# A change to a kernel

A Trainium2 kernel in Tile for eight cores. Each change is traced through the code before it is run; then its result is given, and at the end why.

## The inputs

From the reference program:

~~~python
kernel_name = 'mk_flamingo_gated_d1_seqx_r4_4de3cc'
~~~

The reference program's inputs, by name, type and shape, before any split over the cores:

~~~text
x: bfloat16 [16, 256, 512]
ctx_2048: bfloat16 [16, 256, 512]
g_xattn: bfloat16 [1]
g_ffn: bfloat16 [1]
L0_xattn_Wh: bfloat16 [4, 128, 128]
L0_xattn_wg_w: bfloat16 [512, 512]
L0_xattn_wo_w: bfloat16 [512, 512]
L0_xattn_gn_gamma: bfloat16 [512]
L0_xattn_gn_beta: bfloat16 [512]
L0_ffn_gate_w: bfloat16 [8, 512]
L0_ffn_expert_gate: bfloat16 [8, 352, 512]
L0_ffn_expert_up: bfloat16 [8, 352, 512]
L0_ffn_expert_down: bfloat16 [8, 512, 352]
L0_ffn_shared_gate: bfloat16 [704, 512]
L0_ffn_shared_up: bfloat16 [704, 512]
L0_ffn_shared_down: bfloat16 [512, 704]
~~~

## The kernel

This version passes the check below.

~~~python
import numpy as np
import concourse.bass as bass
from concourse import mybir
F32 = mybir.dt.float32
BF = mybir.dt.bfloat16
ACT = mybir.ActivationFunctionType
OP = mybir.AluOpType
AX = ("core_a", "core_b", "hbm")
X = mybir.AxisListType.X
GROUPS = [list(range(8))]
C = 48
ET = mybir.EngineType
def input_shard_spec():
    return {"x": (None, AX, None)}
def _decay_table():
    H, S = 4, 256
    gam = 1.0 - 2.0 ** (-5.0 - np.arange(H, dtype=np.float64))
    idx = np.arange(S, dtype=np.float64)
    expo = idx[None, :] - idx[:, None]
    D = np.where(expo[None] <= 0, gam[:, None, None] ** np.minimum(expo, 0)[None], 0.0)
    D = D / np.sqrt(D.sum(axis=-1))[:, None, :] / np.sqrt(128.0)
    t = D.reshape(H, 8, 32, 2, 128).transpose(1, 4, 0, 3, 2)
    return np.ascontiguousarray(t.reshape(8, 128, H * 2 * 32)).astype(np.float32)
def _consts():
    c = np.zeros((128, 128 * 3 + C), np.float32)
    c[:, 0:128] = np.eye(128)
    c[:, 128:256] = np.triu(np.ones((128, 128)), 1)
    c[:, 256:384] = 1.0
    c[:, 384:] = np.arange(C)[None, :]
    return c
def kernel(tc, ins, outs):
    nc = tc.nc
    out = outs[0]
    x = ins["x"].rearrange("b s d -> (b s) d")
    ctx = ins["ctx_2048"].rearrange("b s d -> (b s) d")
    eg = ins["L0_ffn_expert_gate"].rearrange("e i h -> (e i) h")
    eu = ins["L0_ffn_expert_up"].rearrange("e i h -> (e i) h")
    ed = ins["L0_ffn_expert_down"].rearrange("e h i -> (e h) i")
    table = nc.inline_tensor(_decay_table(), name="decay_table")
    consts_d = nc.inline_tensor(_consts(), name="small_consts")
    pid = nc.gpsimd.partition_id()
    with tc.sbuf_pool(name="cst", bufs=1) as cst, tc.sbuf_pool(name="wts", bufs=1) as wts, \
            tc.sbuf_pool(name="pha", bufs=1) as pa, tc.psum_pool(name="ps", bufs=2) as ps:
        cons = cst.tile([128, 384 + C], BF, name="cons")
        ident, tri, ones, iota = cons[:, 0:128], cons[:, 128:256], cons[:, 256:384], cons[:, 384:384 + C]
        g2b = cst.tile([128, 2], BF, name="g2b")
        tg = cst.tile([128, 2], F32, name="tg")
        gnv = cst.tile([8, 128], BF, name="gnv")
        gb = cst.tile([128, 8], F32, name="gb")
        gamf, betf = gb[:, 0:4], gb[:, 4:8]
        ones512 = cst.tile([128, 128], BF, name="ones512")
        nc.vector.memset(ones512[:], 1.0 / 512)
        mhalf = cst.tile([128, 4], F32, name="mhalf")
        gw = cst.tile([8, 512], BF, name="gw")
        gwT = cst.tile([128, 4, 8], BF, name="gwT")
        x1 = cst.tile([128, 4, 512], F32, name="x1")
        hT = cst.tile([128, 4, 512], BF, name="hT")
        wgT_p = [wts.tile([128, 4, 704], BF, name=f"wge{e}") for e in range(4)]
        wuT_p = [wts.tile([128, 4, 704], BF, name=f"wue{e}") for e in range(4)]
        wdT_p = [wts.tile([128, 3, 1024], BF, name=f"wde{e}") for e in range(4)]
        wgT_e = [wgT_p[e // 2][:, :, (e % 2) * 352:(e % 2 + 1) * 352] for e in range(8)]
        wuT_e = [wuT_p[e // 2][:, :, (e % 2) * 352:(e % 2 + 1) * 352] for e in range(8)]
        wdT_e = [wdT_p[e // 2][:, :, (e % 2) * 512:(e % 2 + 1) * 512] for e in range(8)]
        wgT_s = wts.tile([128, 4, 704], BF, name="wgs")
        wuT_s = wts.tile([128, 4, 704], BF, name="wus")
        wdT_s = wts.tile([128, 6, 512], BF, name="wds")
        def mi(dt=F32, shape=(128, 512)):
            return ps.tile(list(shape), dt, name="mi", tag="mi", bufs=2)
        xs = pa.tile([128, 4, 512], BF, name="xs")
        Wh = pa.tile([128, 4, 128], BF, name="Wh")
        wg = pa.tile([128, 4, 512], BF, name="wg", tag="wg")
        wo = pa.tile([128, 4, 512], BF, name="wo")
        mask = pa.tile([128, 256], F32, name="mask")
        V = pa.tile([128, 32, 512], BF, name="V", tag="V")
        pct_cm = tc.sbuf_pool(name="pct", bufs=1)
        pct = pct_cm.__enter__()
        pieces = [2, 4, 4, 4, 2]
        cT, owner = [], []
        for i, n in enumerate(pieces):
            t = pct.tile([128, 4, n * 256], BF, name=f"cT{i}")
            cT.append(t)
            owner += [(t, k * 256) for k in range(n)]
        def load_ct(i):
            r0 = sum(pieces[:i]) * 256
            nc.sync.dma_start_transpose(out=cT[i][:], in_=ctx[r0:r0 + pieces[i] * 256, :])
        nc.sync.dma_start(out=xs[:, 0:2, :], in_=x[0:256, :].rearrange("(j p) d -> p j d", p=128))
        nc.sync.dma_start(out=xs[:, 2:4, :], in_=x[256:512, :].rearrange("(j p) d -> p j d", p=128))
        nc.gpsimd.dma_start(out=cons[:], in_=consts_d[:, :])
        nc.sync.dma_start(out=Wh[:], in_=ins["L0_xattn_Wh"].rearrange("h d e -> d h e"))
        load_ct(0)
        nc.gpsimd.dma_start(out=mask[:], in_=table[bass.ds(pid, 1), :, :].rearrange("o p f -> (o p) f"))
        load_ct(1)
        nc.sync.dma_start(out=wg[:], in_=ins["L0_xattn_wg_w"].rearrange("(k p) j -> p k j", p=128))
        load_ct(2)
        load_ct(3)
        load_ct(4)
        nc.sync.dma_start(out=wo[:], in_=ins["L0_xattn_wo_w"].rearrange("(k p) j -> p k j", p=128))
        nc.sync.dma_start_transpose(out=wgT_s[:], in_=ins["L0_ffn_shared_gate"][:, :])
        nc.sync.dma_start_transpose(out=wuT_s[:], in_=ins["L0_ffn_shared_up"][:, :])
        nc.sync.dma_start_transpose(out=wdT_s[:, 0:5, :], in_=ins["L0_ffn_shared_down"][:, 0:640])
        nc.sync.dma_start_transpose(out=wdT_s[:, 5:6, :], in_=ins["L0_ffn_shared_down"][:, 576:704])
        for e in range(4):
            nc.sync.dma_start_transpose(out=wgT_p[e][:], in_=eg[e * 704:(e + 1) * 704, :])
            nc.sync.dma_start_transpose(out=wuT_p[e][:], in_=eu[e * 704:(e + 1) * 704, :])
            nc.sync.dma_start_transpose(out=wdT_p[e][:, 0:2, :], in_=ed[e * 1024:(e + 1) * 1024, 0:256])
            nc.sync.dma_start_transpose(out=wdT_p[e][:, 2:3, :], in_=ed[e * 1024:(e + 1) * 1024, 224:352])
        sched = tc.manual_schedule(engines={ET.PE, ET.DVE, ET.Activation, ET.Pool})
        sched.__enter__()
        warm = cst.tile([128, 1], F32, name="warm")
        nc.vector.memset(warm[:], 0.0)
        nc.scalar.activation(warm[:], warm[:], ACT.Silu)
        nc.scalar.dma_start(out=gnv[0:4, :], in_=ins["L0_xattn_gn_gamma"].rearrange("(k p) -> k p", p=128))
        nc.scalar.dma_start(out=gnv[4:8, :], in_=ins["L0_xattn_gn_beta"].rearrange("(k p) -> k p", p=128))
        nc.scalar.dma_start(out=gw[:], in_=ins["L0_ffn_gate_w"][:, :])
        nc.scalar.dma_start(out=g2b[:, 0:1], in_=ins["g_xattn"].rearrange("(o n) -> o n", o=1).to_broadcast([128, 1]))
        nc.scalar.dma_start(out=g2b[:, 1:2], in_=ins["g_ffn"].rearrange("(o n) -> o n", o=1).to_broadcast([128, 1]))
        nc.vector.memset(mhalf[:], -0.5)
        nc.vector.memset(ones512[:], 1.0 / 512)
        AT = pa.tile([128, 8, 32], BF, name="AT")
        sc = ps.tile([128, 8, 32], F32, name="sc", tag="y", bufs=1)
        def scores(b):
            t, bo = owner[b]
            for h in range(4):
                for tt in range(2):
                    nc.tensor.matmul(sc[:, h * 2 + tt, :], lhsT=t[:, h, bo + tt * 128: bo + tt * 128 + 128],
                                     rhs=qT[:, h, b * 32:(b + 1) * 32], start=(b == 0 and h == 0 and tt == 0), stop=(b == 15),
                                     skip_group_check=True)
        def values(b, act=False):
            t, bo = owner[b]
            for tt in range(2):
                vp = ps.tile([128, 512], F32, name="vp", tag="vg", bufs=3)
                for h in range(4):
                    nc.tensor.matmul(vp[:, h * 128:(h + 1) * 128], lhsT=t[:, h, bo + tt * 128: bo + tt * 128 + 128],
                                     rhs=Wh[:, h, :], start=True, stop=True)
                (nc.vector.tensor_copy if tt and not act else nc.scalar.copy)(V[:, b * 2 + tt, :], vp[:])
        xl = pa.tile([128, 4, 512], BF, name="xl", tag="xlw")
        xlT = pa.tile([128, 4, 512], BF, name="xlT", tag="xlT")
        st = pa.tile([128, 4, 6], F32, name="st")
        mv = pa.tile([128, 4, 2], F32, name="mv")
        rs = pa.tile([128, 4], F32, name="rs")
        whT = pa.tile([128, 4, 128], BF, name="whT")
        Mh = pa.tile([128, 4, 128], BF, name="Mh")
        qT = pa.tile([128, 4, 512], BF, name="qT", tag="qT")
        tp = mi(BF)
        for h in range(4):
            nc.tensor.transpose(tp[:, h * 128:(h + 1) * 128], Wh[:, h, :], ident)
        nc.scalar.copy(whT[:].rearrange("p h e -> p (h e)"), tp[:])
        mp = mi()
        for h in range(4):
            nc.tensor.matmul(mp[:, h * 128:(h + 1) * 128], lhsT=whT[:, h, :], rhs=whT[:, h, :], start=True, stop=True)
        nc.scalar.copy(Mh[:].rearrange("p h e -> p (h e)"), mp[:])
        for j in range(4):
            nc.vector.bn_stats(st[:, j, :], xs[:, j, :])
            nc.vector.bn_aggr(mv[:, j, :], st[:, j, :])
            if j % 2:
                js = slice(j - 1, j + 1)
                nc.vector.tensor_scalar(rs[:, js], mv[:, js, 1], 1e-5, None, OP.add)
                nc.gpsimd.tensor_tensor(rs[:, js], rs[:, js], mhalf[:, js], OP.pow)
        for j in range(4):
            nc.vector.tensor_scalar(xl[:, j, :], xs[:, j, :], mv[:, j, 0:1], rs[:, j:j + 1], OP.subtract, OP.mult)
        values(0)
        for h in range(4):
            tp = mi(BF)
            for j in range(4):
                nc.tensor.transpose(tp[:, j * 128:(j + 1) * 128], xl[:, j, h * 128:(h + 1) * 128], ident)
            (nc.vector.tensor_copy if h % 2 else nc.scalar.copy)(xlT[:, h, :], tp[:])
        values(1)
        for h in range(4):
            qp = mi()
            nc.tensor.matmul(qp[:], lhsT=Mh[:, h, :], rhs=xlT[:, h, :], start=True, stop=True)
            (nc.vector.tensor_copy if h % 2 else nc.scalar.copy)(qT[:, h, :], qp[:])
        for b in range(2, 8):
            values(b)
            scores(b - 2)
        nc.scalar.activation(tg[:], g2b[:], ACT.Tanh)
        scores(6)
        scores(7)
        tp = mi(BF, (128, 40))
        nc.tensor.transpose(tp[:, 0:8], gnv[:], cons[0:8, 0:8])
        for k in range(4):
            nc.tensor.transpose(tp[:, 8 + k * 8:16 + k * 8], gw[:, k * 128:(k + 1) * 128], cons[0:8, 0:8])
        nc.vector.tensor_copy(gb[:], tp[:, 0:8])
        nc.vector.tensor_copy(gwT[:].rearrange("p k e -> p (k e)"), tp[:, 8:40])
        wT = pa.tile([128, 4, 512], BF, name="wT", tag="xlw")
        bW = pa.tile([128, 4, 512], BF, name="bW")
        def gate_w(j):
            wp = mi()
            for k in range(4):
                nc.tensor.matmul(wp[:], lhsT=wg[:, k, j * 128:(j + 1) * 128], rhs=xlT[:, k, :], start=(k == 0), stop=(k == 3))
            wr = pa.tile([128, 512], BF, name="wr", bufs=2)
            nc.scalar.activation(wr[:], wp[:], ACT.Relu)
            return wr
        def gate_scale(j, wr):
            nc.vector.tensor_scalar(wT[:, j, :], wr[:], gamf[:, j:j + 1], None, OP.mult)
            nc.vector.tensor_scalar(bW[:, j, :], wr[:], betf[:, j:j + 1], None, OP.mult)
        gate_scale(0, gate_w(0))
        scores(8)
        scores(9)
        gate_scale(1, gate_w(1))
        for b in range(10, 14):
            scores(b)
        wr2 = gate_w(2)
        wr3 = gate_w(3)
        scores(14)
        scores(15)
        am = pa.tile([128, 256], F32, name="am")
        nc.vector.tensor_tensor(am[:], sc[:].rearrange("p a s -> p (a s)"), mask[:], OP.mult)
        nc.vector.scalar_tensor_tensor(am[:], am[:], -1.0, am[:], OP.mult, OP.max)
        nc.vector.tensor_scalar(AT[:].rearrange("p a s -> p (a s)"), am[:], 1.0, None, OP.max)
        gate_scale(2, wr2)
        gate_scale(3, wr3)
        values(8, True)
        values(9, True)
        base = x1
        def base_mm(j):
            bp = mi() if j < 2 else ps.tile([128, 512], F32, name="bp", tag="oa", bufs=2)
            for k in range(4):
                nc.tensor.matmul(bp[:], lhsT=bW[:, k, j * 128:(j + 1) * 128], rhs=wo[:, k, :], start=(k == 0), stop=(k == 3))
            return bp
        def base_st(j, bp):
            nc.vector.scalar_tensor_tensor(base[:, j, :], bp[:], tg[:, 0:1], xs[:, j, :], OP.mult, OP.add)
        def base_of(j):
            base_st(j, base_mm(j))
        oso = [pa.tile([128, 2, 4, 256], BF, name="oso", tag="qT"), pa.tile([128, 2, 4, 256], BF, name="oso1")]
        def attend(hf):
            Os = oso[hf][:, 0, :, :]
            for hp in range(2):
                oT = ps.tile([128, 2, 256], F32, name="oT", tag="oa", bufs=2)
                for hi in range(2):
                    h = hp * 2 + hi
                    for b in range(8):
                        for tt in range(2):
                            nc.tensor.matmul(oT[:, hi, b * 32:(b + 1) * 32], lhsT=V[:, (hf * 8 + b) * 2 + tt, h * 128:(h + 1) * 128],
                                             rhs=AT[:, h * 2 + tt, :], start=(tt == 0), stop=(tt == 1))
                (nc.vector.tensor_copy if hp and not hf else nc.scalar.copy)(Os[:, hp * 2:hp * 2 + 2, :], oT[:])
        G2 = pa.tile([128, 2, 4, 256], BF, name="G2", tag="wg")
        def center(hf):
            Os, Oq = oso[hf][:, 0, :, :], oso[hf][:, 1, :, :]
            mu = mi(F32, (128, 256))
            for h in range(4):
                nc.tensor.matmul(mu[:], lhsT=ones512[:], rhs=Os[:, h, :], start=(h == 0), stop=(h == 3))
            for hp in range(2):
                hs = slice(hp * 2, hp * 2 + 2)
                nc.vector.tensor_tensor(Os[:, hs, :], Os[:, hs, :], mu[:].rearrange("p (o t) -> p o t", o=1).to_broadcast([128, 2, 256]), OP.subtract)
                nc.scalar.activation(Oq[:, hs, :], Os[:, hs, :], ACT.Square, scale=1.0 / 64.0)
        def center_g(hf):
            cs = slice(hf * 256, hf * 256 + 256)
            for hp in range(2):
                hs = slice(hp * 2, hp * 2 + 2)
                nc.vector.tensor_tensor(G2[:, hf, hs, :], oso[hf][:, 0, hs, :], wT[:, hs, cs], OP.mult)
        gst = [pa.tile([128, 3, 2], F32, name=f"gst{i}") for i in range(2)]
        rs2 = [pa.tile([128, 2], F32, name=f"rs2{i}") for i in range(2)]
        st2 = [pa.tile([128, 2, 6], F32, name=f"st2{i}") for i in range(2)]
        mv2 = [pa.tile([128, 2, 2], F32, name=f"mv2{i}") for i in range(2)]
        def stats(hf):
            Oq = oso[hf][:, 1, :, :]
            sp = mi(F32, (128, 2))
            for j in range(2):
                for h in range(4):
                    nc.tensor.matmul(sp[:, j:j + 1], lhsT=Oq[:, h, j * 128:(j + 1) * 128], rhs=ones[:, 0:1],
                                     start=(h == 0), stop=(h == 3))
            g = gst[hf]
            nc.vector.tensor_scalar(g[:, 0, :], sp[:], 4096.0 / 512, 1e-3, OP.mult, OP.add)
            nc.gpsimd.tensor_tensor(g[:, 1, :], g[:, 0, :], mhalf[:, 0:2], OP.pow)
        def project(hf, j):
            p1 = mi() if hf else ps.tile([128, 512], F32, name="p1", tag="vg", bufs=3)
            for k in range(4):
                nc.tensor.matmul(p1[:], lhsT=G2[:, hf, k, j * 128:(j + 1) * 128], rhs=wo[:, k, :], start=(k == 0), stop=(k == 3))
            return p1
        def residual(hf, j, p1):
            jj = hf * 2 + j
            if j == 0:
                nc.vector.tensor_scalar(gst[hf][:, 2, :], gst[hf][:, 1, :], tg[:, 0:1], None, OP.mult)
            nc.vector.scalar_tensor_tensor(x1[:, jj, :], p1[:], gst[hf][:, 2, j:j + 1], base[:, jj, :], OP.mult, OP.add)
            nc.vector.bn_stats(st2[hf][:, j, :], x1[:, jj, :])
            nc.vector.bn_aggr(mv2[hf][:, j, :], st2[hf][:, j, :])
            nc.vector.tensor_scalar(rs2[hf][:, j:j + 1], mv2[hf][:, j, 1:2], 1e-5, None, OP.add)
            nc.gpsimd.tensor_tensor(rs2[hf][:, j:j + 1], rs2[hf][:, j:j + 1], mhalf[:, 0:1], OP.pow)
        attend(0)
        values(10, True)
        center(0)
        center_g(0)
        base_of(0)
        stats(0)
        p1 = [project(0, 0)]
        bp1 = base_mm(1)
        p1.append(project(0, 1))
        values(11, True)
        values(12, True)
        hh = pa.tile([128, 4, 512], BF, name="hh", tag="xlT")
        def norm2(hf, j):
            jj = hf * 2 + j
            nc.vector.tensor_scalar(hh[:, jj, :], x1[:, jj, :], mv2[hf][:, j, 0:1], rs2[hf][:, j:j + 1], OP.subtract, OP.mult)
        def transpose_hh(hf, j):
            jj = hf * 2 + j
            tp = mi(BF)
            for h in range(4):
                nc.tensor.transpose(tp[:, h * 128:(h + 1) * 128], hh[:, jj, h * 128:(h + 1) * 128], ident)
            nc.vector.tensor_copy(hT[:, :, jj * 128:(jj + 1) * 128], tp[:].rearrange("p (h t) -> p h t", h=4))
        residual(0, 0, p1[0])
        base_st(1, bp1)
        residual(0, 1, p1[1])
        b2 = base_mm(2)
        norm2(0, 0)
        transpose_hh(0, 0)
        values(13, True)
        b3 = base_mm(3)
        norm2(0, 1)
        values(14, True)
        values(15, True)
        transpose_hh(0, 1)
        base_st(2, b2)
        base_st(3, b3)
        pct_cm.__exit__(None, None, None)
        with tc.sbuf_pool(name="pm", bufs=1) as pm:
            cwb = pm.tile([128, 4, 8], BF, name="cwb")
            Ph = [pa.tile([128, 2, 8, C], BF, name="Ph", tag="bW"), None]
            sl = pm.tile([128, 2, 8], F32, name="sl")
            fullest = pm.tile([1, 3], F32, name="fullest")
            fullest_i = pm.tile([1, 1], mybir.dt.int32, name="fullest_i")
            S = {}
            rt = {}
            bc = lambda a: a.to_broadcast([128, 2, 8])
            def logits_mm(hf):
                j0 = hf * 2
                lp = mi(F32, (128, 2, 8))
                for j in range(2):
                    for k in range(4):
                        nc.tensor.matmul(lp[:, j, :], lhsT=hT[:, k, (j0 + j) * 128:(j0 + j + 1) * 128], rhs=gwT[:, k, :], start=(k == 0), stop=(k == 3))
                r = pm.tile([128, 6, 2, 8], F32, name="r", bufs=2)
                lg, tt_, ee, sel, posm, m8 = (r[:, i, :, :] for i in range(6))
                selb = pm.tile([128, 2, 8], BF, name="selb", bufs=2)
                rt[hf] = (lg, tt_, ee, sel, posm, m8, selb)
                nc.vector.tensor_copy(lg, lp[:])
                for j in range(2):
                    nc.vector.max(m8[:, j, :], lg[:, j, :])
                nc.vector.tensor_tensor(sel, lg, bc(m8[:, :, 1:2]), OP.is_ge)
                nc.vector.tensor_copy(selb[:], sel)
                nc.vector.tensor_tensor(lg, lg, bc(m8[:, :, 0:1]), OP.subtract)
                nc.scalar.activation(tt_, lg, ACT.Tanh, scale=0.5)
                nc.vector.tensor_scalar(posm, sel, -1024.0, 1024.0, OP.mult, OP.add)
            def slots(hf):
                lg, tt_, ee, sel, posm, m8, selb = rt[hf]
                pp = mi(F32, (128, 3, 8))
                nc.tensor.matmul(pp[:, 0, :], lhsT=tri, rhs=selb[:, 0, :], start=True, stop=True)
                nc.tensor.matmul(pp[:, 1, :], lhsT=ones, rhs=selb[:, 0, :], start=True, stop=False)
                nc.tensor.matmul(pp[:, 1, :], lhsT=tri, rhs=selb[:, 1, :], start=False, stop=True)
                for j in range(2):
                    nc.tensor.matmul(pp[:, 2, :], lhsT=ones, rhs=selb[:, j, :], start=(j == 0), stop=(j == 1))
                nc.vector.tensor_tensor(posm, posm, pp[:, 0:2, :], OP.add)
                nc.vector.tensor_reduce(fullest[0:1, hf:hf + 1], pp[0:1, 2, :], axis=X, op=OP.max)
                if hf:
                    nc.vector.tensor_tensor(fullest[0:1, 2:3], fullest[0:1, 0:1], fullest[0:1, 1:2], OP.max)
                    nc.vector.tensor_copy(fullest_i[0:1, :], fullest[0:1, 2:3])
            def one_hot(hf, i):
                posm = rt[hf][4]
                j, e0 = i % 2, i // 2 * 4
                nc.vector.tensor_tensor(Ph[hf][:, j, e0:e0 + 4, :], posm[:, j, e0:e0 + 4].rearrange("p (e o) -> p e o", o=1).to_broadcast([128, 4, C]),
                                        iota.rearrange("p (o c) -> p o c", o=1).to_broadcast([128, 4, C]), OP.is_equal)
            def weights(hf):
                lg, tt_, ee, sel, posm, m8, selb = rt[hf]
                ss = pm.tile([128, 2, 2], F32, name="ss", bufs=2)
                nc.vector.tensor_scalar(ee, tt_, -1.0, 1.0, OP.mult, OP.add)
                nc.vector.tensor_scalar(tt_, tt_, 1.0, None, OP.add)
                nc.vector.reciprocal(ee, ee)
                nc.vector.tensor_tensor(ee, ee, tt_, OP.mult)
                nc.vector.reduce_sum(ss[:, :, 0], ee, axis=X)
                nc.vector.tensor_tensor(ee, ee, sel, OP.mult)
                nc.vector.reduce_sum(ss[:, :, 1], ee, axis=X)
                nc.vector.scalar_tensor_tensor(ss[:, :, 1], ss[:, :, 0], 1e-20, ss[:, :, 1], OP.mult, OP.add)
                nc.vector.reciprocal(ss[:, :, 1], ss[:, :, 1])
                nc.vector.tensor_tensor(cwb[:, hf * 2:hf * 2 + 2, :], ee, bc(ss[:, :, 1:2]), OP.mult)
            def slot_weights(hf):
                wsl = mi(F32, (128, 8))
                for e in range(8):
                    for j in range(2):
                        nc.tensor.matmul(wsl[0:C, e:e + 1], lhsT=Ph[hf][:, j, e, :], rhs=cwb[:, hf * 2 + j, e:e + 1], start=(j == 0), stop=(j == 1))
                nc.vector.tensor_copy(sl[0:C, hf, :], wsl[0:C, :])
            def scatter_mat(hf, q):
                s4 = pm.tile([128, 4, 256], BF, name="S", bufs=4)
                tp = mi(BF, (128, 4, 256))
                for e in range(4):
                    for j in range(2):
                        nc.tensor.transpose(tp[0:C, e, j * 128:(j + 1) * 128], Ph[hf][:, j, q * 4 + e, :], ident)
                nc.scalar.copy(s4[0:C, :, :], tp[0:C, :, :])
                S[hf, q] = s4
            ob = [pm.tile([128, 2, 512], BF, name=f"ob{i}") for i in range(2)]
            ev = pa.tile([128, 2, 8, 1024], BF, name="ev", tag="V")
            acc = {}
            I0S = [0, 128, 256, 384, 512, 576]
            def shared_m(a, m, hf, c0, n):
                gu = ps.tile([128, 512], F32, name="gu", tag="vg", bufs=3)
                for half, w in ((0, wgT_s), (1, wuT_s)):
                    for k in range(4):
                        nc.tensor.matmul(gu[:, half * 256 + c0:half * 256 + c0 + n], lhsT=w[:, k, I0S[m]:I0S[m] + 128],
                                         rhs=hT[:, k, hf * 256 + c0:hf * 256 + c0 + n], start=(k == 0), stop=(k == 3))
                s = pm.tile([128, 256], BF, name="s", bufs=2)
                nc.scalar.activation(s[:, 0:n], gu[:, c0:c0 + n], ACT.Silu)
                nc.vector.tensor_tensor(a[:, m, c0:c0 + n], s[:, 0:n], gu[:, 256 + c0:256 + c0 + n], OP.mult)
            def shared_down(a, j, dst, start, stop):
                for m in range(6):
                    n = 64 if m == 4 else 128
                    nc.tensor.matmul(dst[:], lhsT=a[0:n, m, j * 128:(j + 1) * 128], rhs=wdT_s[0:n, m, :], start=start and m == 0, stop=stop and m == 5)
            def new_acc(hf):
                acc[hf] = [ps.tile([128, 512], F32, name="acc", tag="oa", bufs=2) for _ in range(2)]
            def leftovers():
                cwo = pm.tile([128, 4, 8], F32, name="cwo")
                for hf in range(2):
                    sel, posm = rt[hf][3], rt[hf][4]
                    o = cwo[:, hf * 2:hf * 2 + 2, :]
                    nc.vector.scalar_tensor_tensor(o, posm, float(C), sel, OP.is_ge, OP.mult)
                    nc.vector.tensor_tensor(o, o, cwb[:, hf * 2:hf * 2 + 2, :], OP.mult)
                    nc.vector.tensor_scalar(o, o, tg[:, 1:2], None, OP.mult)
                for e in range(8):
                    for hf in range(2):
                        a = pm.tile([128, 6, 256], BF, name="a", bufs=2)
                        for m, i0 in enumerate([0, 128, 224]):
                            gu = ps.tile([128, 512], F32, name="gu", tag="vg", bufs=3)
                            for half, w in ((0, wgT_e[e]), (1, wuT_e[e])):
                                for k in range(4):
                                    nc.tensor.matmul(gu[:, half * 256:(half + 1) * 256], lhsT=w[:, k, i0:i0 + 128],
                                                     rhs=hT[:, k, hf * 256:(hf + 1) * 256], start=(k == 0), stop=(k == 3))
                            s = pm.tile([128, 256], BF, name="s", bufs=2)
                            nc.scalar.activation(s[:], gu[:, 0:256], ACT.Silu)
                            nc.vector.tensor_tensor(a[:, m, :], s[:], gu[:, 256:512], OP.mult)
                        for j in range(2):
                            yp = mi()
                            for m in range(3):
                                n = 96 if m == 1 else 128
                                nc.tensor.matmul(yp[:], lhsT=a[0:n, m, j * 128:(j + 1) * 128], rhs=wdT_e[e][0:n, m, :], start=(m == 0), stop=(m == 2))
                            jj = hf * 2 + j
                            nc.vector.scalar_tensor_tensor(x1[:, jj, :], yp[:], cwo[:, jj, e:e + 1], x1[:, jj, :], OP.mult, OP.add)
            xes, gus, aes, yes = {}, {}, {}, {}
            def r_gather(hf, e):
                xp = mi(F32, (128, 4 * C))
                for c in range(4):
                    for j in range(2):
                        nc.tensor.matmul(xp[:, c * C:(c + 1) * C], lhsT=hh[:, hf * 2 + j, c * 128:(c + 1) * 128],
                                         rhs=Ph[hf][:, j, e, :], start=(j == 0), stop=(j == 1))
                xe = pm.tile([128, 4, C], BF, name="xe", bufs=2)
                nc.vector.tensor_copy(xe[:].rearrange("p c n -> p (c n)"), xp[:])
                xes[hf, e] = xe
            def r_gateup(hf, e):
                xe = xes.pop((hf, e))
                gp, up = (ps.tile([128, 3 * C], F32, name="gu", tag="vg", bufs=3) for _ in range(2))
                s = pm.tile([128, 3 * C], BF, name="se", bufs=2)
                ae = pm.tile([128, 3 * C], BF, name="ae", bufs=2)
                for p_, w in ((gp, wgT_e[e]), (up, wuT_e[e])):
                    for m, i0 in enumerate([0, 128, 224]):
                        for k in range(4):
                            nc.tensor.matmul(p_[:, m * C:(m + 1) * C], lhsT=w[:, k, i0:i0 + 128], rhs=xe[:, k, :], start=(k == 0), stop=(k == 3))
                    if p_ is gp:
                        nc.scalar.activation(s[:], gp[:], ACT.Silu)
                nc.vector.tensor_tensor(ae[:], s[:], up[:], OP.mult)
                aes[hf, e] = ae
            def r_down(hf, e):
                ae = aes.pop((hf, e))
                yp = ps.tile([128, 512], F32, name="yp", tag="y", bufs=1)
                for m in range(3):
                    n = 96 if m == 1 else 128
                    nc.tensor.matmul(yp[0:C, :], lhsT=ae[0:n, m * C:(m + 1) * C], rhs=wdT_e[e][0:n, m, :], start=(m == 0), stop=(m == 2))
                ye = pm.tile([128, 512], BF, name="ye", bufs=2)
                nc.scalar.activation(ye[0:C, :], yp[0:C, :], ACT.Copy, scale=sl[0:C, hf, e:e + 1])
                yes[hf, e] = ye
            def r_scatter(hf, e, start, stop):
                ye = yes.pop((hf, e))
                for j in range(2):
                    nc.tensor.matmul(acc[hf][j][:], lhsT=S[hf, e // 4][0:C, e % 4, j * 128:(j + 1) * 128], rhs=ye[0:C, :],
                                     start=start, stop=stop)
            def finish_tile(hf, j):
                nc.vector.scalar_tensor_tensor(ob[hf][:, j, :], acc[hf][j][:], tg[:, 1:2], x1[:, hf * 2 + j, :], OP.mult, OP.add)
            def emit(cc, hf):
                inc = cc.remote_dma_broadcast_einops(ev[:, hf, :, :], ob[hf][:].rearrange("p j d -> p (j d)"),
                                                     remote_sem=cc.sems[hf], repeat="R p f -> S p R f")
                cc.wait_inc(cc.sems[hf], inc, acquire=[ev[:, hf, :, :]])
                for j in range(2):
                    for b4 in range(4):
                        b = (hf * 2 + j) * 4 + b4
                        nc.sync.dma_start(out=out[b, :, :].rearrange("(r s) d -> s r d", r=8),
                                          in_=ev[b4 * 32:(b4 + 1) * 32, hf, :, j * 512:(j + 1) * 512])
            logits_mm(0)
            a0 = pm.tile([128, 6, 256], BF, name="a", bufs=2)
            shared_m(a0, 0, 0, 0, 256)
            slots(0)
            for m in range(1, 5):
                shared_m(a0, m, 0, 0, 256)
                one_hot(0, m - 1)
            shared_m(a0, 5, 0, 0, 256)
            weights(0)
            attend(1)
            r_gather(0, 0)
            new_acc(0)
            shared_down(a0, 0, acc[0][0], True, False)
            r_gather(0, 1)
            center(1)
            shared_down(a0, 1, acc[0][1], True, False)
            slot_weights(0)
            scatter_mat(0, 0)
            r_gateup(0, 0)
            scatter_mat(0, 1)
            center_g(1)
            Ph[1] = pm.tile([128, 2, 8, C], BF, name="P1", tag="P")
            seq = [(hf, e) for hf in range(2) for e in range(8)]
            n = len(seq)
            for i in range(n + 1):
                if i + 2 < n:
                    r_gather(*seq[i + 2])
                if i + 1 < n:
                    r_gateup(*seq[i + 1])
                if i < n:
                    r_down(*seq[i])
                if i >= 1:
                    hf, e = seq[i - 1]
                    if (hf, e) == (1, 0):
                        new_acc(1)
                    r_scatter(hf, e, start=(hf == 1 and e == 0), stop=(hf == 0 and e == 7))
                    if (hf, e) == (0, 7):
                        for j in range(2):
                            finish_tile(0, j)
                        emit(cc, 0)
                if i == 0:
                    stats(1)
                    residual(1, 0, project(1, 0))
                elif i == 1:
                    residual(1, 1, project(1, 1))
                    norm2(1, 0)
                elif i == 2:
                    norm2(1, 1)
                    transpose_hh(1, 0)
                elif i == 3:
                    transpose_hh(1, 1)
                    logits_mm(1)
                elif i == 4:
                    cc_cm = tc.collective(replica_groups=GROUPS, shared_outs=[ev[:]], sems=2)
                    cc = cc_cm.__enter__()
                    slots(1)
                    for q in range(2):
                        one_hot(1, q)
                elif i == 5:
                    for q in range(2, 4):
                        one_hot(1, q)
                    weights(1)
                elif i == 6:
                    most = nc.values_load(fullest_i[0:1, 0:1], engines=[ET.PE, ET.DVE, ET.Activation], min_val=0, max_val=256)
                    with tc.If(most > C):
                        leftovers()
                    slot_weights(1)
                    scatter_mat(1, 0)
                elif i == 7:
                    scatter_mat(1, 1)
            a1 = pm.tile([128, 6, 256], BF, name="a", bufs=2)
            for j in range(2):
                for m in range(6):
                    shared_m(a1, m, 1, j * 128, 128)
                if j:
                    shared_down(a1, 0, acc[1][0], False, True)
                    finish_tile(1, 0)
            shared_down(a1, 1, acc[1][1], False, True)
            finish_tile(1, 1)
            emit(cc, 1)
            cc_cm.__exit__(None, None, None)
            sched.__exit__(None, None, None)
~~~

## The check

Each version is built for the chip and then run in the instruction-level simulator with its race detector on. The run must end, and the outputs must be finite and agree with the reference within bounds. A version can fail by a data race, a semaphore race, a deadlock, NaN or inf, wrong values, a read of memory that it has not written, or a refusal by the build. The simulator fills memory that was never written with NaN and refuses most reads of bytes that still belong to an earlier tile. Tile gives a tile its slot at its first write; tiles of one tag take their slots in the order in which the code first writes them, while other ready work may be reordered; a deadlock over slots is found when the kernel is built.

## Change 1, to the kernel above

~~~diff
--- before.py
+++ after.py
@@ -55,12 +55,10 @@
         gwT = cst.tile([128, 4, 8], BF, name="gwT")
         x1 = cst.tile([128, 4, 512], F32, name="x1")
         hT = cst.tile([128, 4, 512], BF, name="hT")
-        wgT_p = [wts.tile([128, 4, 704], BF, name=f"wge{e}") for e in range(4)]
-        wuT_p = [wts.tile([128, 4, 704], BF, name=f"wue{e}") for e in range(4)]
-        wdT_p = [wts.tile([128, 3, 1024], BF, name=f"wde{e}") for e in range(4)]
-        wgT_e = [wgT_p[e // 2][:, :, (e % 2) * 352:(e % 2 + 1) * 352] for e in range(8)]
-        wuT_e = [wuT_p[e // 2][:, :, (e % 2) * 352:(e % 2 + 1) * 352] for e in range(8)]
-        wdT_e = [wdT_p[e // 2][:, :, (e % 2) * 512:(e % 2 + 1) * 512] for e in range(8)]
+        wgT_a = wts.tile([128, 4, 8 * 352], BF, name="wge")
+        wuT_a = wts.tile([128, 4, 8 * 352], BF, name="wue")
+        wdT_a = wts.tile([128, 3, 8 * 512], BF, name="wde")
+        wgT_e, wuT_e, wdT_e = ([w[:, :, e * n:(e + 1) * n] for e in range(8)] for w, n in ((wgT_a, 352), (wuT_a, 352), (wdT_a, 512)))
         wgT_s = wts.tile([128, 4, 704], BF, name="wgs")
         wuT_s = wts.tile([128, 4, 704], BF, name="wus")
         wdT_s = wts.tile([128, 6, 512], BF, name="wds")
@@ -100,10 +98,10 @@
         nc.sync.dma_start_transpose(out=wdT_s[:, 0:5, :], in_=ins["L0_ffn_shared_down"][:, 0:640])
         nc.sync.dma_start_transpose(out=wdT_s[:, 5:6, :], in_=ins["L0_ffn_shared_down"][:, 576:704])
         for e in range(4):
-            nc.sync.dma_start_transpose(out=wgT_p[e][:], in_=eg[e * 704:(e + 1) * 704, :])
-            nc.sync.dma_start_transpose(out=wuT_p[e][:], in_=eu[e * 704:(e + 1) * 704, :])
-            nc.sync.dma_start_transpose(out=wdT_p[e][:, 0:2, :], in_=ed[e * 1024:(e + 1) * 1024, 0:256])
-            nc.sync.dma_start_transpose(out=wdT_p[e][:, 2:3, :], in_=ed[e * 1024:(e + 1) * 1024, 224:352])
+            nc.sync.dma_start_transpose(out=wgT_a[:, :, e * 704:(e + 1) * 704], in_=eg[e * 704:(e + 1) * 704, :])
+            nc.sync.dma_start_transpose(out=wuT_a[:, :, e * 704:(e + 1) * 704], in_=eu[e * 704:(e + 1) * 704, :])
+            nc.sync.dma_start_transpose(out=wdT_a[:, 0:2, e * 1024:(e + 1) * 1024], in_=ed[e * 1024:(e + 1) * 1024, 0:256])
+            nc.sync.dma_start_transpose(out=wdT_a[:, 2:3, e * 1024:(e + 1) * 1024], in_=ed[e * 1024:(e + 1) * 1024, 224:352])
         sched = tc.manual_schedule(engines={ET.PE, ET.DVE, ET.Activation, ET.Pool})
         sched.__enter__()
         warm = cst.tile([128, 1], F32, name="warm")
@@ -411,25 +409,23 @@
                     nc.vector.scalar_tensor_tensor(o, posm, float(C), sel, OP.is_ge, OP.mult)
                     nc.vector.tensor_tensor(o, o, cwb[:, hf * 2:hf * 2 + 2, :], OP.mult)
                     nc.vector.tensor_scalar(o, o, tg[:, 1:2], None, OP.mult)
-                for e in range(8):
-                    for hf in range(2):
-                        a = pm.tile([128, 6, 256], BF, name="a", bufs=2)
-                        for m, i0 in enumerate([0, 128, 224]):
-                            gu = ps.tile([128, 512], F32, name="gu", tag="vg", bufs=3)
-                            for half, w in ((0, wgT_e[e]), (1, wuT_e[e])):
-                                for k in range(4):
-                                    nc.tensor.matmul(gu[:, half * 256:(half + 1) * 256], lhsT=w[:, k, i0:i0 + 128],
-                                                     rhs=hT[:, k, hf * 256:(hf + 1) * 256], start=(k == 0), stop=(k == 3))
-                            s = pm.tile([128, 256], BF, name="s", bufs=2)
-                            nc.scalar.activation(s[:], gu[:, 0:256], ACT.Silu)
-                            nc.vector.tensor_tensor(a[:, m, :], s[:], gu[:, 256:512], OP.mult)
-                        for j in range(2):
-                            yp = mi()
-                            for m in range(3):
-                                n = 96 if m == 1 else 128
-                                nc.tensor.matmul(yp[:], lhsT=a[0:n, m, j * 128:(j + 1) * 128], rhs=wdT_e[e][0:n, m, :], start=(m == 0), stop=(m == 2))
-                            jj = hf * 2 + j
-                            nc.vector.scalar_tensor_tensor(x1[:, jj, :], yp[:], cwo[:, jj, e:e + 1], x1[:, jj, :], OP.mult, OP.add)
+                with tc.For_i(0, 8) as e:
+                    a = pm.tile([128, 3, 512], BF, name="a", bufs=2)
+                    for m, i0 in enumerate([0, 128, 224]):
+                        gp, up = (ps.tile([128, 512], F32, name="gu", tag="vg", bufs=3) for _ in range(2))
+                        for p_, w in ((gp, wgT_a), (up, wuT_a)):
+                            for k in range(4):
+                                nc.tensor.matmul(p_[:], lhsT=w[:, k, bass.ds(e * 352 + i0, 128)], rhs=hT[:, k, :], start=(k == 0), stop=(k == 3))
+                        s = pm.tile([128, 512], BF, name="ye", bufs=2)
+                        nc.scalar.activation(s[:], gp[:], ACT.Silu)
+                        nc.vector.tensor_tensor(a[:, m, :], s[:], up[:], OP.mult)
+                    for jj in range(4):
+                        yp = mi()
+                        for m in range(3):
+                            n = 96 if m == 1 else 128
+                            nc.tensor.matmul(yp[:], lhsT=a[0:n, m, jj * 128:(jj + 1) * 128], rhs=wdT_a[0:n, m, bass.ds(e * 512, 512)],
+                                             start=(m == 0), stop=(m == 2))
+                        nc.vector.scalar_tensor_tensor(x1[:, jj, :], yp[:], cwo[:, jj, bass.ds(e, 1)], x1[:, jj, :], OP.mult, OP.add)
             xes, gus, aes, yes = {}, {}, {}, {}
             def r_gather(hf, e):
                 xp = mi(F32, (128, 4 * C))
@@ -541,7 +537,7 @@
                         one_hot(1, q)
                     weights(1)
                 elif i == 6:
-                    most = nc.values_load(fullest_i[0:1, 0:1], engines=[ET.PE, ET.DVE, ET.Activation], min_val=0, max_val=256)
+                    most = nc.values_load(fullest_i[0:1, 0:1], min_val=0, max_val=256)
                     with tc.If(most > C):
                         leftovers()
                     slot_weights(1)
~~~

### Trace

**Step 1. The hunks.**
- Hunk 1: twelve routed weight tiles in `wts` become `wgT_a` and `wuT_a` [128,4,2816] and `wdT_a` [128,3,4096]. The per-expert views are taken from them.
- Hunk 2: the sixteen transposing DMAs write column slices of these tiles.
- Hunk 3: `leftovers()` becomes a device loop `tc.For_i(0, 8)` over all 512 tokens at once. It uses tags `a`, `vg`, `mi` and now `ye` (for `s`), with run-time column offsets in lhsT, rhs and one pointer scalar.
- Hunk 4: `values_load` loses its engine list, so the `If` concerns every engine.

**Step 2. Space and views.** The gate tiles were 4 × 4 × 704 × 2 = 22,528 bytes per partition; now 4 × 2816 × 2 = 22,528. Down was 4 × 3 × 1024 × 2 = 24,576; now 3 × 4096 × 2 = 24,576. There is no growth. The generator gives three lists of eight: expert 5 of gate is columns 1760:2112. Before, it was tile 2, columns 352:704, and tile 2 begins at 1408, so it is the same data.

**Step 3. The transposes.** For e=0 the gate slice is 0:704, for e=2 1408:2112, for e=3 2112:2816. Sources are 704 rows by 512 columns, giving [128,4,704] as before. What differs is that a destination block no longer follows its neighbour: the pitch is 2816 elements, 5632 bytes. Is that still legal? The Trainium skill (DMA page) asks for a 2-byte dtype, an SBUF destination, a multiple of 16 on the partition dimension and 32-byte alignment. 5632 = 176 × 32, 1408 = 44 × 32, and the down offsets 2048 and 8192 divide as well. Dim 0 still carries the partitions. All transposes remain on the sync queue, one stream, so two streams cannot corrupt each other. Every column is covered: down chunks 0 and 1 from `0:256`, chunk 2 from `224:352`, for e=0..3.

**Step 4. Is the branch taken?** A half holds 256 tokens, each with two selected experts: 512 choices over 8 experts, a mean of 64. The fullest expert therefore has at least 64, and `most > C` with C=48 is true. The new loop does run, and its values count.

**Step 5. Loop arithmetic.** e=0, m=0: lhsT columns 0:128. e=0, m=2: 224:352. e=3, m=1: 1056+128=1184, up to 1312. e=7, m=2: 2464+224=2688, up to 2816, exactly the end. Down at e=7 reads 3584:4096, again the end. `cwo[:, jj, bass.ds(e, 1)]` ends at column 7. m=1 uses 96 rows (hidden 128..223) and m=2 128 rows (224..351): each hidden unit once. `a[0:n, m, jj * 128:...]` for jj=3 is 384:512 of 512, and x1's jj is the same tile. The old code gave jj = hf*2+j with identical content. The values agree.

**Step 6. Readiness of inputs.** `hT[:, k, :]` now reads all 512 columns. Half 1 was written by `transpose_hh(1, 0)` at i=2 and `transpose_hh(1, 1)` at i=3. `cwb` half 1 is written by `weights(1)` at i=5, posm by `slots(1)` at i=4, `tg` long before. x1 tiles 2 and 3 come from `residual(1, ...)` at i=0 and 1. The `If` is at i=6. No unwritten byte is read.

**Step 7. PSUM.** `gp` and `up` are [128,512] fp32, 2048 bytes, one bank each, N=512. One matmul chain fills each, with start at k=0. Three `vg` slots serve six tiles a trip: gp0, up0, gp1 occupy three, and up1 waits for gp0's Silu read, which needs nothing later. `yp` over `mi` has four tiles in two slots, each freed by its x1 update. At the `If`, `r_gather(1,0)`'s xp has been copied and the gate/up tiles of (0,7) are read. The `acc[0]` group stays open across the branch, in `oa` banks that the loop never addresses, so its has_written bits are untouched. `scalar_tensor_tensor` takes one PSUM tensor, x1 and an fp32 pointer scalar from SBUF, all starting at partition 0: legal.

**Step 8. Tag `ye`.** At i=6 `r_down(0,6)` has written a ye whose reader, `r_scatter(0,6)`, comes at i=7, behind the `If`. The ye of (0,5) was read by `r_scatter` at i=6, before the `If`. So one of the two slots is held throughout. Can `s` for m=1 need the held slot? Under strict rotation m=0 would take (0,5)'s slot and m=1 would wait for (0,6)'s, which is released only after the branch: a deadlock. But a slot is given at first write from the free ones. m=0's `s` is released by `tensor_tensor(a[:, m, :], ...)`, and m=1 can take the same slot. ACT waits on DVE, and DVE waits only on PE's `up`. PE's `up` for m=1 needs gp0's bank, already read. No cycle follows with free-slot allocation. The size is 1024 bytes, equal to ye.

**Step 9. Tag `a`.** [128,3,512] and [128,6,256] are both 3072 bytes. `a0` had its last read in `shared_down(a0, 1, ...)` before the sequence, and `a1` comes after it. One `a` per trip uses one slot.

**Step 10. Loop barriers and the engine list.** The back edge drains all engines, so all five must enter the loop. With the old list, Pool and SP would not have the branch value; now they do. `fullest_i` is written by `slots(1)` at i=4. SP's input DMAs wait on nothing after the branch; the output DMAs belong to `emit`, at i=8 and the end. Pool's last pow precedes it, in `residual(1, 1)`. Every core may reach the barrier alone, as it is a local one. Does the barrier wait on a peer? The remote waits `cc.wait_inc` are in `emit`, after the `If`. A peer's earlier broadcast raises `cc.sems[0]`; whether the loop's semaphore reset spares it lies with the builder, but the reset concerns semaphores used in the loop, and the body uses none of cc's.

**Step 11. Run-time offsets.** PE gets e * 352 + i0 for lhsT and e * 512 for rhs; DVE gets e as the pointer scalar's column. Elements are bf16 and fp32, so each start is element-aligned. The steps stay in the free dimension. The Trainium skill does not forbid a register-held start; it notes that such addresses skip the alignment check. How the builder lowers a dynamic pointer scalar, a loop inside a branch inside an open collective, or a two-argument `For_i` is not in the printed lines.

**Step 12. Weighing.** No arithmetic, bounds or readiness fault appears. The riskiest new access is `s` under tag `ye` while (0,6)'s ye is live. It is closed by the release at `nc.vector.tensor_tensor(a[:, m, :], s[:], up[:], OP.mult)`, which returns the other slot. What remains is a deadlock over that slot, or a build refusal of the nested loop. The forecast is a pass, with moderate confidence.

Verdict before the run: it passes the check (chance of passing: 66 in 100).

### Result

The version deadlocked.

~~~text
concourse.bass_interp.DeadlockException: Deadlock detected!
Tile ye_1582 (needed by I-1551, BassTileConditionalBlock from kernel.py::541) is waiting for a slot of tag 'ye' (without tag= or offset=, a tile's tag is its name) of pool 'pm' (bufs=2); only 1 of that tag's slots is held (by ye_1533), but this control-flow block can't start until as many are free as its body uses.
If the tiles on a line above must be live at the same time, raise bufs= for their tag or give some of them another tag.
Core 0, ins I-1632, InstMatmult from kernel.py::375 deadlocked waiting for instruction I-1551, BassTileConditionalBlock from kernel.py::541 to start in instruction I-1632
Core 0, ins I-1632, InstMatmult from kernel.py::375 deadlocked waiting for instruction I-1627, InstMatmult from kernel.py::426 to start in instruction I-1632
Core 0, ins I-1633, InstMatmult from kernel.py::375 deadlocked waiting for instruction I-1627, InstMatmult from kernel.py::426 to start in instruction I-1633
Core 0, ins I-1633, InstMatmult from kernel.py::375 deadlocked waiting for instruction I-1632, InstMatmult from kernel.py::375 to start in instruction I-1633
Core 0, ins I-1634, InstMatmult from kernel.py::375 deadlocked waiting for instruction I-1633, InstMatmult from kernel.py::375 to start in instruction I-1634
Core 0, ins I-1636, InstMatmult from kernel.py::375 deadlocked waiting for instruction I-1627, InstMatmult from /op
~~~

## Trying a fix

The first line says that the `If` (I-1551, kernel.py::541) cannot start until `ye` has as many free slots as its body uses; one of two is held, by ye_1533. At i=6 `r_down(0, 6)` fills a `ye` whose reader, `r_scatter(0, 6)`, comes at i=7, behind the branch. The body's three `s` tiles, one per m, now carry `name="ye", bufs=2`, so it likely counts both slots. Step 8 took one reused slot as enough; the block needs its slots before it starts. The matmuls at 375, in `slot_weights(1)`, wait behind the block. The change's `name="ye"` set this off. A repair can use a tag idle across the branch. Tag `s` is: its tiles belong to `shared_m`, for `a0` before the sequence and `a1` after it.

~~~diff
--- before.py
+++ after.py
@@ -417,5 +417,5 @@
                             for k in range(4):
                                 nc.tensor.matmul(p_[:], lhsT=w[:, k, bass.ds(e * 352 + i0, 128)], rhs=hT[:, k, :], start=(k == 0), stop=(k == 3))
-                        s = pm.tile([128, 512], BF, name="ye", bufs=2)
+                        s = pm.tile([128, 512], BF, name="s", bufs=2)
                         nc.scalar.activation(s[:], gp[:], ACT.Silu)
                         nc.vector.tensor_tensor(a[:, m, :], s[:], up[:], OP.mult)
~~~

Both `s` slots are free at the `If`, so the body can have two while ye_1533 stays live. The `s` slots grow from 512 to 1024 bytes, 1024 more per partition in total. By count `pm` then holds about 27,200 bytes, below the 32,768 that `pct` gave back. Tags `a`, `vg` and `mi` have their slots free there. The remaining risk is a fault hidden so far: run-time offsets, or the loop's barrier inside the open collective. A pass is likelier. Chance of passing: 80 in 100.

The patched version passed the check.

The run confirms that tag `s` closes the deadlock and that the nested loop builds and agrees with the reference in the simulator; the patched version was not run on a chip. It cures the fault for the check, adds no order around the live `ye` and gives up 1024 bytes per partition. `bufs=3` on every `ye` tile would cost as much, but no run tested it, and the body's three tiles might then use all three slots. How many slots the block counts rests on the message's wording.

## Why change 1 failed

The message gives the rule: a control-flow block starts only when as many slots of a tag are free as its body uses. The block waits as a unit, so it does not matter that one slot could serve the three tiles in turn. Before change 1 the body drew `s` from tag `s`, whose tiles `shared_m` had already finished with.

On a chip. The build stops while the instructions are being ordered, so no program exists and nothing reaches a chip.

The trace in hindsight. Step 8 went wrong. It found the right tile and the right reader behind the `If`, then closed with "No cycle follows with free-slot allocation" because m=1 "can take the same slot". That treats the body's tiles as if each asked for a slot separately, where the branch is scheduled as one unit. Step 12 repeated the false closure, although it did name a deadlock over that slot among what remained. The recounts of space, offsets, chunk widths and banks in steps 2, 3, 5 and 7 hold. What step 11 left open, the loop inside a branch inside an open collective, built and passed in the patched version.

To carry over. When a body inside an `If` or loop borrows a tag from the surrounding pipeline, count the tiles of that tag that are live across the block's entry and read after it, and require that the remaining slots are as many as the body's tiles use when the tag is free, here both of the two, and not just one reused in turn.
